# A change to a kernel

A Trainium2 kernel in raw Bass. Each change is traced through the code before it is run; then its result is given, and at the end why.

## The inputs

The reference program's inputs, by name, type and shape:

~~~text
L0_attn_x: float32 [2, 1024, 256]
L0_attn_Wqk: float32 [256, 256]
L0_attn_bqk: float32 [256]
L0_attn_Wv: float32 [256, 256]
L0_attn_bv: float32 [256]
L0_attn_Wu: float32 [256, 256]
L0_attn_bu: float32 [256]
L0_attn_Wo: float32 [256, 256]
L0_attn_bo: float32 [256]
L0_attn_ln_g: float32 [256]
L0_attn_ln_b: float32 [256]
L0_ffn_gate_w: float32 [8, 256]
L0_ffn_w1: float32 [8, 512, 256]
L0_ffn_w2: float32 [8, 256, 512]
L0_ffn_w3: float32 [8, 512, 256]
~~~

## The kernel

This version passes the check below. Parts that the changes do not touch are left out, as marked.

~~~python
import math
from contextlib import ExitStack
import concourse.bass as bass
from concourse import mybir
F32 = mybir.dt.float32
F16 = mybir.dt.float16
I32 = mybir.dt.int32
ALU = mybir.AluOpType
ACT = mybir.ActivationFunctionType
AX = mybir.AxisListType
P = 128
D = 256
KD = D // P
TOKENS = 2048
BATCHES = 2
TT = TOKENS // P
TB = TT // BATCHES
NP = TT // 2
HD = 16
E = 8
I = 512
IC = I // P
TOPK = 2
ST = TOPK * TOKENS // P + E - 1
SPARE = 2 * P
NV = 3
WCOLS = 2 * KD * I + IC * D
W1, W3, W2 = 0, KD * I, 2 * KD * I
AC = E + 4 * D
GATE, WU, WQ, WO = 0, E, E + D, E + 3 * D
SCALE = 64.0
K_SCALE = SCALE
V_SCALE = 2.0 * SCALE
KV_SCALE = 1.0 / K_SCALE
EPS = 1e-5
BIG = 1e30
CH = 4
XM = CH + (TT - CH) // 2
DVE_TURNED = (5, 9, 13)
DVE_LO = 13
NEWTON = 3
RING = 8
GATE_SCALE = 1024.0
EARLY = 5
FEW = 4
PLACES = 16
PAIR_AT = [4 + 3 * p for p in range(NP)]
FIN_AFTER = {PAIR_AT[2 * i + 1] + 4: (2 * i, 2 * i + 2) for i in range(NP // 2)}
ROUTE_WORDS = 3 * TT * E + 2 * TOPK * TT * E + 6 * TT + TOPK * TT + E * TT + 3 * E + E * E \
    + 2 * ST * (E - 1) + 4 * ST
RSQRT_OPS = 2 + 3 * NEWTON
def build(nc, x, wattn, wexp, params, bias_rows, out):
    ctx = ExitStack()
    with ctx:
        def sb(name, shape, dt=F32):
            return ctx.enter_context(nc.sbuf_tensor(name, shape, dt))
        def psum(name):
            return ctx.enter_context(nc.psum_tensor(name, [P, 512], F32))
        def sem(name):
            return ctx.enter_context(nc.semaphore(name))
        def view(base, start, shape, dt=F32):
            n = 1
            for s in shape:
                n *= s
            words = n if dt != F16 else n // 2
            v = base[:, start:start + words]
            if dt != F32:
                v = v.bitcast(dt)
            if len(shape) == 2:
                v = v.rearrange("p (a b) -> p a b", b=shape[1])
            if len(shape) == 3:
                v = v.rearrange("p (a b c) -> p a b c", b=shape[1], c=shape[2])
            return v
        regions = sb("regions", [P, (E + 2) * WCOLS])
        w16 = regions[:, 0:E * WCOLS].bitcast(F16).rearrange("p (e h c) -> p e h c", e=E, h=2)
        attn32 = view(regions, 9 * WCOLS, [KD * AC])
        wa16 = sb("wa16", [P, 2, KD * AC], F16)
        area = sb("area", [P, TT * D])
        xrow16 = sb("xrow16", [P, TT, 2 * D], F16)
        xT = sb("xT", [P, TT, 2 * KD, P], F16)
        kT = xT
        xn32 = sb("xn32", [P, TT, D])
        uT = xn32[:, :, :].rearrange("p t d -> p (t d)")
        qv_bias = regions[0:2, 0:2 * D]
        qv_bias32 = regions[0:2, 2 * D:4 * D]
        qv_bias16 = sb("qv_bias16", [2, 2 * D], F16)
        row_no = sb("row_no", [2, 1])
        o_bias = sb("o_bias", [P, D])
        par = sb("par", [P, 3, KD])
        ident = sb("ident", [P, P], F16)
        strict = sb("strict", [P, P], F16)
        ones = sb("ones", [P, P], F16)
        kv_mask = sb("kv_mask", [P, P])
        rev = sb("rev", [P, E])
        before = sb("before", [P, E, E])
# ... lines 96 to 103 left out
        rstd = sb("rstd", [P, TT])
        m16 = sb("m16", [P, TT, E], F16)
        slot = sb("slot", [P, TOPK * TT], I32)
        slot_lo = sb("slot_lo", [P, TOPK * TT], F16)
# ... lines 108 to 136 left out
        sums16 = xrow16[:, :, :].rearrange("p t c -> p (t c)")
        stage = sums16.bitcast(F32)
        lo_hot = sums16[:, 0:TOPK * TT * P].rearrange("p (n c) -> p n c", c=P)
        rows16 = sums16[:, TOPK * TT * P:TOPK * TT * (P + NV * ST)].rearrange("p (n v s) -> p n v s", v=NV, s=ST)
        xg = [xg_all[:, r, :].rearrange("p (c i) -> p c i", i=P) for r in range(4)]
        hi_hot = xg_all[:, :, :].rearrange("p r c -> p (r c)")[:, 0:TOPK * TT * ST].rearrange(
            "p (n s) -> p n s", s=ST)
        s32 = [view(stage, I * r, [I]) for r in range(2)]
        xgr = [view(stage, I * 6 + D * r, [2 * D], F16) for r in range(FEW)]
        xgr += [view(regions, E * WCOLS + D * (4 + r), [2 * D], F16) for r in range(PLACES)]
        h16 = [view(stage, I * (2 + r), [2, I], F16) for r in range(2)]
        hT = [view(stage, I * (4 + r), [2 * IC, P], F16) for r in range(2)]
        ysb = [view(area, at, [D]) for at in (0, D, 3072, 3072 + D)]
        ysb += [view(regions, E * WCOLS + D * r, [D]) for r in range(RING - 4)]
        bank = [psum(f"bank{i}") for i in range(8)]
        ps_gate, ps_route, ps_total, ps_rows = bank[0], bank[1], bank[4], bank[0]
        ps_k, ps_v, ps_kv = (bank[2], bank[6]), (bank[3], bank[7]), bank[4:6]
        ps_x, ps_u = bank[2:4] + bank[6:8], bank[6:8]
        ps_a, ps_b = bank[0:2], bank[2:4]
        ps_y = bank[4:6]
        ps_c0, ps_c1 = bank[6], bank[7]
        xsplit = nc.dram_tensor("xsplit", [TOKENS, 2 * D], F16, kind="Internal").ap()
        x_first = sem("x_first")
        x_mid = sem("x_mid")
        x_last = sem("x_last")
        attn_loaded = sem("attn_loaded")
        bias_loaded = sem("bias_loaded")
        raw_loaded = [sem(f"raw_loaded{e}") for e in range(E)]
        pool_const = sem("pool_const")
        consts_ready = sem("consts_ready")
        log_scale_set = sem("log_scale_set")
        qv_bias_loaded = sem("qv_bias_loaded")
        bias_hi = sem("bias_hi")
        bias_scaled = sem("bias_scaled")
        bias_lo = sem("bias_lo")
        warm_done = sem("warm_done")
        attn_hi = sem("attn_hi")
        attn_lo = sem("attn_lo")
        w_hi = sem("w_hi")
        w_lo = sem("w_lo")
# ... lines 177 to 188 left out
        route_step = sem("route_step")
# ... lines 190 to 192 left out
        totals_done = sem("totals_done")
        ranks_done = sem("ranks_done")
# ... lines 195 to 227 left out
        y_added = [sem(f"y_added{i}") for i in range(2)]
        u_done = sem("u_done")
        uT_ready = sem("uT_ready")
        gates_ready = sem("gates_ready")
        o_done = sem("o_done")
# ... lines 233 to 244 left out
        fin_ready = sem("fin_ready")
        fin_added = sem("fin_added")
        held = sem("held")
        def wait(eng, semaphore, value):
            if not (isinstance(value, int) and value <= 0):
                eng.wait_ge(semaphore, value)
        def fin(p):
            return uT[:, p * KD * 2 * P:(p + 1) * KD * 2 * P]
        x_tiles = x.rearrange("(t p) d -> p t d", p=P)
        out_pairs = out[0:TOKENS, :].rearrange("(i j p) d -> p i j d", j=2, p=P)
        split_tiles = xsplit.rearrange("(t p) c -> p t c", p=P)
        def place(t):
            return t % FEW if t < 2 * FEW else FEW + t % PLACES
        def visit(t):
            return t // FEW if t < 2 * FEW else (t - 2 * FEW) // PLACES
        def phase(t, back):
            return PAIR_AT.index(t - back) if t - back in PAIR_AT else None
        block = ctx.enter_context(nc.Block())
        @block.sync
        def _(sp):
            sp.dma_start(view(area, 0, [CH, D]), x_tiles[:, 0:CH, :]).then_inc(x_first, 16)
            sp.dma_start(qv_bias[:], bias_rows[0:2 * D].partition_broadcast(2)).then_inc(qv_bias_loaded, 16)
            sp.dma_start(view(area, CH * D, [XM - CH, D]), x_tiles[:, CH:XM, :]).then_inc(x_mid, 16)
            sp.dma_start(view(area, XM * D, [TT - XM, D]), x_tiles[:, XM:TT, :]).then_inc(x_last, 16)
            sp.dma_start(attn32, wattn).then_inc(attn_loaded, 16)
            sp.dma_start(par[:], params).then_inc(bias_loaded, 16)
            sp.dma_start(o_bias[:], bias_rows[2 * D:3 * D].partition_broadcast(P)).then_inc(bias_loaded, 16)
            def load_expert(e):
                sp.dma_start(regions[:, (e + 2) * WCOLS:(e + 3) * WCOLS], wexp[e]).then_inc(raw_loaded[e], 16)
            def store_split(c):
                last = CH * (c + 1)
                sp.wait_ge(xl_ready, min(last, DVE_LO))
                if last > DVE_LO:
                    sp.wait_ge(xl_dve, last - DVE_LO)
                sp.dma_start(split_tiles[:, CH * c:last, :], xrow16[:, CH * c:last, :]).then_inc(split_stored, 16)
            load_expert(0)
            load_expert(1)
            for c in range(TT // CH):
                store_split(c)
                load_expert(2 + c)
            load_expert(E - 2)
            sp.wait_ge(attn_lo, 1 + KD)
            load_expert(E - 1)
            def transpose_k(g):
                sp.wait_ge(kl_ready, 2 * (g + 1))
                sp.dma_start_transpose(kT[:, CH * g:CH * (g + 1), :, :].rearrange("p t c i -> p (t c) i"),
                                       krow[g % 2][:, :, :].rearrange("p t d -> p (t d)")).then_inc(kT_done[g % 2], 16)
            def load_x(t):
                sp.wait_ge(gathered[place(t)], 16 * (visit(t) + 1))
                wait(sp, b_done, t - 3)
                sp.dma_start_transpose(xg[t % 4], xgr[place(t)]).then_inc(xg_loaded[t % 4], 16)
            def turn_h(t):
                sp.wait_ge(hl_ready, t + 1)
                wait(sp, y_done, t - 1)
                sp.dma_start_transpose(hT[t % 2], h16[t % 2][:, :, :].rearrange("p h i -> p (h i)")
                                       ).then_inc(hT_done[t % 2], 16)
            for t in range(3):
# ... lines 302 to 308 left out
            for i in range(2):
                sp.wait_ge(y_added[i], 16 * (1 + (ST + 1 - i) // 2))
            sp.wait_ge(fin_added, 16 * NP)
        @block.gpsimd
        def _(pool):
# ... lines 314 to 317 left out
            g.memset(before[:], 1.0).then_inc(pool_const, 1)
            g.memset(ones[:], 1.0).then_inc(pool_const, 1)
            g.iota(rev[:], pattern=[[-1, E]], base=E, channel_multiplier=0,
                   allow_small_or_imprecise_dtypes=True).then_inc(pool_const, 1)
# ... lines 322 to 349 left out
            pool.wait_ge(qv_bias_loaded, 16)
            g.tensor_scalar(qv_bias[:, 0:D], qv_bias[:, 0:D], SCALE, SCALE, ALU.mult, ALU.add
                            ).then_inc(bias_scaled, 1)
            g.tensor_scalar(qv_bias[:, D:2 * D], qv_bias[:, D:2 * D], SCALE, None, ALU.mult
                            ).then_inc(bias_scaled, 1)
            for t in range(DVE_LO):
# ... lines 356 to 364 left out
            def gather(t):
                if FEW <= t < 2 * FEW:
                    pool.wait_ge(xg_loaded[t % 4], 16)
                if t == 2 * FEW:
                    pool.wait_ge(w_lo, E)
                if t >= 2 * FEW + PLACES:
                    pool.wait_ge(xg_loaded[t % 4], 16 * ((t - PLACES) // 4 + 1))
                g.indirect_dma_start(xgr[place(t)], None, xsplit,
                                     bass.IndirectOffsetOnAxis(ap=row_in[:, t:t + 1], axis=0)
                                     ).then_inc(gathered[place(t)], 16)
# ... lines 375 to 381 left out
            def added_first(t, i):
                return pool.value_load(added_before[0:1, i, t:t + 1], min_val=16, max_val=16 * (ST + 1))
            def add_expert(t):
                pool.wait_ge(y_ready, t + 1)
                for i in range(2):
                    pool.wait_ge(y_added[i], added_first(t, i))
                    pool.sem_inc(held, 1)
                pool.wait_ge(y_added[t % 2], 16 * (1 + t // 2))
                g.indirect_dma_start(out, bass.IndirectOffsetOnAxis(ap=row_out[:, t:t + 1], axis=0),
                                     ysb[t % RING], None, compute_op=ALU.add).then_inc(y_added[t % 2], 16)
            def add_attention(p0, p1, n):
                for i in range(2):
                    pool.wait_ge(y_added[i], 16 * (1 + (n + 1 - i) // 2))
                for p in range(p0, p1):
                    pool.wait_ge(fin_ready, p + 1)
                    g.dma_start(out_pairs[:, p, :, :], fin(p).rearrange("p (j d) -> p j d", d=D),
                                accum_op=ALU.add).then_inc(fin_added, 16)
                for t in range(2 * FEW + PLACES + 3 * p0, min(ST, 2 * FEW + PLACES + 3 * p1)):
                    gather(t)
                pool.wait_ge(fin_added, 16 * p1)
# ... lines 402 to 411 left out
        def _(act):
# ... lines 413 to 417 left out
            def x_hi(t):
                act.wait_ge(xn_ready, t + 1)
                a.activation(xrow16[:, t, 0:D], xn32[:, t, :], ACT.Copy).then_inc(xh_ready, 1)
            def xT_out(t):
                act.wait_ge(x_turned, t + 1)
                a.activation(xT[:, t, :, :].rearrange("p c i -> p (c i)"), ps_x[t % CH][:],
                             ACT.Copy).then_inc(xT_act, 1)
            act.wait_ge(shift_ready, 1)
            for t in range(CH):
                a.activation(xn32[:, t, :], view(area, t * D, [D]), ACT.Identity, bias=shift[:, t:t + 1],
                             scale=rstd[:, t:t + 1]).then_inc(xn_ready, 1)
                x_hi(t)
            for t in range(CH):
                xT_out(t)
            act.wait_ge(attn_loaded, 16)
            a.activation(wa16[:, 0, :], attn32, ACT.Copy, scale=SCALE).then_inc(attn_hi, 1)
            x_hi(CH)
            x_hi(CH + 1)
            x_hi(CH + 2)
            for t in range(CH, TT):
                for more in (2 * t - 1, 2 * t):
                    if more < TT:
                        x_hi(more)
                if t not in DVE_TURNED:
                    xT_out(t)
            def raw(e):
                return regions[:, (e + 2) * WCOLS:(e + 3) * WCOLS]
            def hi(e):
                act.wait_ge(raw_loaded[e], 16)
                a.activation(w16[:, e, 0, :], raw(e), ACT.Copy, scale=SCALE).then_inc(w_hi, 1)
            act.wait_ge(bias_lo, 2)
            hi(0)
            act.wait_ge(gap_ready, 1)
            a.activation(gate2[:], gap_in[:], ACT.Exp, scale=1.0 / SCALE).then_inc(gexp_ready, 1)
            def exps(p):
                if p >= 2:
                    act.wait_ge(kl_ready, p - 1)
                    act.wait_ge(kv_mm, p - 1)
                act.wait_ge(k_done, p + 1)
                a.activation(k32[p % 2].rearrange("p j d -> p (j d)"), ps_k[p % 2][:], ACT.Exp,
                             bias=log_scale[:, 0:1], scale=1.0 / SCALE).then_inc(exps_ready, 1)
                act.wait_ge(v_done, p + 1)
                a.activation(v32[p % 2].rearrange("p j d -> p (j d)"), ps_v[p % 2][:], ACT.Tanh, scale=0.5 / SCALE
                             ).then_inc(exps_ready, 1)
            def k_pair(p):
                return krow[p // 2 % 2][:, 2 * (p % 2):2 * (p % 2) + 2, :]
            def halves(p):
                if p == 4 or p == 6:
                    act.wait_ge(kT_done[p // 2 % 2], 16)
                if p == 2:
                    act.wait_ge(added_ready, 1)
                    act.wait_ge(row_gate_ready, 1)
                act.wait_ge(kv32_ready, 2 * (p + 1))
                a.activation(k_pair(p)[:, :, 0:D], k32[p % 2], ACT.Copy, bias=-SCALE).then_inc(kh_ready, 1)
                a.activation(k32[p % 2], k32[p % 2], ACT.Copy, bias=-SCALE).then_inc(kh_ready, 1)
            def kv_halves(b):
                act.wait_ge(kvm_ready, 2 * (b + 1))
                a.activation(kv16[:, b, 0, :], kvm[:, :, :].rearrange("p c d -> p (c d)"), ACT.Copy
                             ).then_inc(kv_hi, 1)
            def u_out(p):
                act.wait_ge(u_done, p + 1)
                if p == 0:
                    act.wait_ge(bias_loaded, 32)
                for c in range(KD):
                    a.activation(uT[:, (p * KD + c) * 2 * P:(p * KD + c + 1) * 2 * P],
                                 ps_u[p % 2][:, c * 2 * P:(c + 1) * 2 * P], ACT.Identity,
                                 bias=par[:, 0, c:c + 1], scale=1.0 / SCALE).then_inc(uT_ready, 1)
            exps(0)
            hi(1)
            for p in range(4):
                u_out(p)
            halves(0)
            for p in range(4, NP):
                u_out(p)
            exps(1)
            exps(2)
            halves(1)
            act.wait_ge(w_lo, 1)
            hi(2)
            exps(3)
            halves(2)
            act.wait_ge(w_lo, 2)
            hi(3)
            exps(4)
            halves(3)
            kv_halves(0)
            exps(5)
            halves(4)
            act.wait_ge(w_lo, 3)
            hi(4)
            exps(6)
            halves(5)
            exps(7)
            halves(6)
            halves(7)
            a.activation(warm[:], log_scale[:], ACT.Silu).then_inc(warm_done, 1)
            kv_halves(1)
            def silu(t):
                act.wait_ge(a_done, t + 1)
                wait(act, hl_ready, t - 1)
                a.activation(s32[t % 2], ps_a[t % 2][:], ACT.Silu, scale=1.0 / SCALE).then_inc(s_ready, 1)
            def h_hi(t):
                act.wait_ge(h_ready, t + 1)
                wait(act, hT_done[t % 2], 16 * (t // 2))
                a.activation(h16[t % 2][:, 0, :], s32[t % 2], ACT.Copy).then_inc(hh_ready, 1)
            def y_out(t):
                act.wait_ge(y_done, t + 1)
                if t == 0:
                    act.wait_ge(row_gate_ready, 1)
                    for i in range(2):
                        act.wait_ge(kT_done[i], 8 * (TT // CH))
                if t == 4:
                    act.wait_ge(w_lo, 7)
                if t >= RING:
                    act.wait_ge(y_added[t % 2], 16 * (2 + (t - RING) // 2))
                a.activation(ysb[t % RING], ps_y[t % 2][:, 0:D], ACT.Copy, scale=row_gate[:, t:t + 1]
                             ).then_inc(y_ready, 1)
            def u_gates(p):
                if p == 0:
                    act.wait_ge(uT_ready, KD * NP)
                a.activation(fin(p), fin(p), ACT.Silu).then_inc(gates_ready, 1)
            def n_hi(p):
                act.wait_ge(n_ready, 2 * (p + 1))
                if p == 0:
                    for i in range(2):
                        act.wait_ge(kT_done[i], 8 * (TT // CH))
                wait(act, nT_done, p)
                a.activation(n16[:, :, 0:D], n32, ACT.Copy).then_inc(nh_ready, 1)
            def y_norm(p):
                act.wait_ge(nT_done, p + 1)
                wait(act, z_ready, p)
                for c in range(KD):
                    a.activation(yT[:, c, :], ps_c0[:, c * 2 * P:(c + 1) * 2 * P], ACT.Identity,
                                 bias=par[:, 2, c:c + 1], scale=par[:, 1, c:c + 1]).then_inc(yT_ready, 1)
            def z_hi(p):
                act.wait_ge(z_ready, p + 1)
                wait(act, f_done, p)
                a.activation(z16[:, 0, :], z32, ACT.Copy).then_inc(zh_ready, 1)
# ... lines 556 to 574 left out
        def _(dve):
            v = nc.vector
            v.memset(log_scale[:], math.log(SCALE) - 1.0).then_inc(log_scale_set, 1)
            def rsqrt(y, var, ve, sq, eps, done, call):
                n = [RSQRT_OPS * call]
                def link(instruction):
                    n[0] = n[0] + 1
                    instruction.then_inc(done, 1)
                    dve.wait_ge(done, n[0])
# ... lines 584 to 590 left out
            def norm(t0, n, call):
                for t in range(t0, t0 + n):
                    if t == CH:
                        dve.wait_ge(x_mid, 16)
                    if t == XM:
                        dve.wait_ge(x_last, 16)
                    v.bn_stats(stats[:, t, :], area[:, t * D:(t + 1) * D]).then_inc(st_done, 1)
                for t in range(t0, t0 + n):
                    dve.wait_ge(st_done, t + 1)
                    v.bn_aggr(mv[:, t, :], stats[:, t, :]).then_inc(mv_done, 1)
                dve.wait_ge(mv_done, t0 + n)
                rsqrt(rstd[:, t0:t0 + n], mv[:, t0:t0 + n, 1:2].rearrange("p t a -> p (t a)"),
                      newton[:, 0, t0:t0 + n], newton[:, 1, t0:t0 + n], EPS, rstd_done, call)
                v.scalar_tensor_tensor(shift[:, t0:t0 + n], mv[:, t0:t0 + n, 0:1].rearrange("p t a -> p (t a)"),
                                       -1.0, rstd[:, t0:t0 + n], ALU.mult, ALU.mult).then_inc(shift_ready, 1)
            def rows(t0, n):
                for t in range(t0, t0 + n):
                    v.tensor_scalar(xn32[:, t, :], area[:, t * D:(t + 1) * D], rstd[:, t:t + 1], shift[:, t:t + 1],
                                    ALU.mult, ALU.add).then_inc(xn_ready, 1)
            def attn_part(chunks, c0, c1):
                def cols(u):
                    return u.rearrange("p (k c) -> p k c", c=AC)[:, chunks, c0:c1]
                v.scalar_tensor_tensor(cols(wa16[:, 1, :]), cols(attn32), SCALE, cols(wa16[:, 0, :]),
                                       ALU.mult, ALU.subtract).then_inc(attn_lo, 1)
            def x_lo_dve(t):
                dve.wait_ge(xh_ready, t + 1)
                v.tensor_tensor(xrow16[:, t, D:2 * D], xn32[:, t, :], xrow16[:, t, 0:D],
                                ALU.subtract).then_inc(xl_dve, 1)
            def xT_out_dve(t):
                dve.wait_ge(x_turned, t + 1)
                v.tensor_copy(xT[:, t, :, :].rearrange("p c i -> p (c i)"), ps_x[t % CH][:]
                              ).then_inc(xT_dve, 1)
            dve.wait_ge(x_first, 16)
            norm(0, CH, 0)
            norm(CH, TT - CH, 1)
            dve.wait_ge(shift_ready, 2)
            dve.wait_ge(xn_ready, CH)
            rows(CH, TT - CH)
            dve.wait_ge(attn_hi, 1)
            attn_part(slice(0, KD), 0, E)
            for n in range(TT - DVE_LO):
                xT_out_dve(DVE_TURNED[n])
                x_lo_dve(DVE_LO + n)
                if n < KD:
                    attn_part(slice(n, n + 1), E, AC)
            def expert_lo(e):
                dve.wait_ge(w_hi, e + 1)
                v.scalar_tensor_tensor(w16[:, e, 1, :], regions[:, (e + 2) * WCOLS:(e + 3) * WCOLS], SCALE,
                                       w16[:, e, 0, :], ALU.mult, ALU.subtract).then_inc(w_lo, 1)
            def k_map(p):
                dve.wait_ge(exps_ready, 2 * p + 1)
                k = k32[p % 2].rearrange("p j d -> p (j d)")
                v.scalar_tensor_tensor(k, k, SCALE, ps_k[p % 2][:], ALU.min, ALU.max).then_inc(kv32_ready, 1)
            def v_map(p):
                dve.wait_ge(exps_ready, 2 * p + 2)
                vals = v32[p % 2].rearrange("p j d -> p (j d)")
                v.scalar_tensor_tensor(vals, vals, 1.0, ps_v[p % 2][:], ALU.add, ALU.mult).then_inc(kv32_ready, 1)
            def maps(p):
                k_map(p)
                v_map(p)
            def k_lo(p):
                half = krow[p // 2 % 2][:, 2 * (p % 2):2 * (p % 2) + 2, :]
                dve.wait_ge(kh_ready, 2 * (p + 1))
                v.tensor_tensor(half[:, :, D:2 * D], k32[p % 2], half[:, :, 0:D], ALU.subtract).then_inc(kl_ready, 1)
            at = [TT * D - ROUTE_WORDS]
            def tmp(shape):
                n = 1
                for s in shape:
                    n *= s
                at[0] += n
                return view(area, at[0] - n, shape)
            count = [0]
            def chain(instruction, meanwhile=None, t=0):
                count[0] += 1
                instruction.then_inc(route_step, 1)
                if meanwhile:
                    meanwhile(t)
                dve.wait_ge(route_step, count[0])
# ... lines 669 to 680 left out
            def per_tile(u):
                return u.unsqueeze(2).broadcast_to([P, TT, E])
            def per_expert(u):
                return u.unsqueeze(1).broadcast_to([P, TT, E])
            dve.wait_ge(consts_ready, 1)
            dve.wait_ge(scores_done, TT)
            sc = ps_gate[:, 0:TT * E].rearrange("p (t e) -> p t e", e=E)
            chain(v.tensor_reduce(first, sc, AX.X, ALU.max))
            chain(v.tensor_tensor(hit1, sc, per_tile(first), ALU.is_equal))
# ... lines 690 to 698 left out
            chain(v.tensor_tensor(hit2, per_expert(rev[:]), per_tile(i2), ALU.is_equal))
            v.tensor_tensor(m16[:], hit1, hit2, ALU.add).then_inc(mask_ready, 1)
            dve.wait_ge(gexp_ready, 1)
            chain(v.tensor_scalar(ge1, gate2[:], 1.0 / GATE_SCALE, 1.0 / GATE_SCALE, ALU.mult, ALU.add))
# ... lines 703 to 707 left out
            dve.wait_ge(totals_done, 1)
            total = ps_total[:, 0:E]
            chain(v.tensor_tensor(over, total.unsqueeze(2).broadcast_to([P, E, TT]),
                                  step128[:].unsqueeze(1).broadcast_to([P, E, TT]), ALU.is_gt))
# ... lines 712 to 715 left out
            chain(v.scalar_tensor_tensor(dest, per_expert(base), float(P),
                                         ps_route[:, 0:TT * E].rearrange("p (t e) -> p t e", e=E),
                                         ALU.mult, ALU.add))
            chain(v.tensor_tensor(part, hits, dest.rearrange("p t e -> p (t e)").unsqueeze(1).broadcast_to(
# ... lines 720 to 726 left out
            def per_row(u):
                return u.unsqueeze(2).broadcast_to([P, TOPK * TT, ST])
            v.tensor_tensor(hi_hot, per_row(slot_hi[:]), tile128[:].unsqueeze(1).broadcast_to([P, TOPK * TT, ST]),
                            ALU.is_equal).then_inc(hi_hot_ready, 1)
# ... lines 731 to 734 left out
            dve.wait_ge(hi_hot_ready, 1)
            for n, value in enumerate((token1[:], gates16[:, 0, :], gates16[:, 1, :])):
                v.tensor_tensor(rows16[:, :, n, :], hi_hot, per_row(value), ALU.mult).then_inc(rows_ready, 1)
            def expert_tables():
# ... lines 739 to 751 left out
            def row_tables():
                dve.wait_ge(rows_done, 1)
                token = ps_rows[:, 0:ST]
                v.tensor_scalar(row_in[:], token, -1.0, 0.0, ALU.add, ALU.max).then_inc(row_in_ready, 1)
                chain(v.scalar_tensor_tensor(is_pad, token, 0.0, spare1[:, 0:ST], ALU.is_equal, ALU.mult))
                v.scalar_tensor_tensor(row_out[:], token, -1.0, is_pad, ALU.add, ALU.add).then_inc(row_out_ready, 1)
                chain(v.tensor_copy(row_gate[:], ps_rows[:, ST:2 * ST]))
                chain(v.tensor_tensor(row_gate[:], row_gate[:], ps_rows[:, 2 * ST:3 * ST], ALU.add))
                v.tensor_scalar(row_gate[:], row_gate[:], 1.0 / (GATE_SCALE * SCALE), None, ALU.mult
                                ).then_inc(row_gate_ready, 1)
            def kv_blocks(b):
                dve.wait_ge(kv_mm, NP // BATCHES * (b + 1))
                if b > 0:
                    dve.wait_ge(kv_ready, b)
                for c in range(KD):
                    v.tensor_tensor(kvm[:, c, :], ps_kv[c][:, 0:P], kv_mask[:], ALU.mult
                                    ).then_inc(kvm_ready, 1)
            def kv_lo(b):
                dve.wait_ge(kv_hi, b + 1)
                v.tensor_tensor(kv16[:, b, 1, :], kvm[:, :, :].rearrange("p c d -> p (c d)"),
                                kv16[:, b, 0, :], ALU.subtract).then_inc(kv_ready, 1)
            expert_lo(0)
            maps(1)
            row_tables()
            k_lo(0)
            maps(2)
            k_lo(1)
            expert_tables()
            expert_lo(1)
            maps(3)
            k_lo(2)
            expert_lo(2)
            maps(4)
            k_lo(3)
            kv_blocks(0)
            kv_lo(0)
            expert_lo(3)
            maps(5)
            k_lo(4)
            maps(6)
            k_lo(5)
            expert_lo(4)
            maps(7)
            k_lo(6)
            k_lo(7)
            kv_blocks(1)
            kv_lo(1)
            def h_mul(t):
                dve.wait_ge(b_done, t + 1)
                dve.wait_ge(s_ready, t + 1)
                wait(dve, hh_ready, t - 1)
                v.scalar_tensor_tensor(s32[t % 2], ps_b[t % 2][:], 1.0 / SCALE, s32[t % 2],
                                       ALU.mult, ALU.mult).then_inc(h_ready, 1)
            def h_lo(t):
                dve.wait_ge(hh_ready, t + 1)
                v.tensor_tensor(h16[t % 2][:, 1, :], s32[t % 2], h16[t % 2][:, 0, :], ALU.subtract
                                ).then_inc(hl_ready, 1)
# ... lines 809 to 821 left out
            def n_rows(p):
                wait(dve, nl_ready, p)
                for j in range(2):
                    v.tensor_scalar(n32[:, j, :], ps_c1[:, j * D:(j + 1) * D], mv2[:, j, 0:1],
                                    rstd2[:, j:j + 1], ALU.subtract, ALU.mult).then_inc(n_ready, 1)
            def n_lo(p):
                dve.wait_ge(nh_ready, p + 1)
                v.tensor_tensor(n16[:, :, D:2 * D], n32, n16[:, :, 0:D], ALU.subtract
                                ).then_inc(nl_ready, 1)
            def z_mul(p):
                dve.wait_ge(yT_ready, 2 * (p + 1))
                dve.wait_ge(gates_ready, p + 1)
                wait(dve, zl_ready, p)
                v.tensor_tensor(z32, yT[:, :, :].rearrange("p c t -> p (c t)"), fin(p), ALU.mult
                                ).then_inc(z_ready, 1)
            def z_lo(p):
                dve.wait_ge(zh_ready, p + 1)
                v.tensor_tensor(z16[:, 1, :], z32, z16[:, 0, :], ALU.subtract).then_inc(zl_ready, 1)
            def finish(p):
                dve.wait_ge(f_done, p + 1)
                v.scalar_tensor_tensor(fin(p).rearrange("p (j d) -> p j d", d=D),
                                       ps_c0[:, :].rearrange("p (j d) -> p j d", d=D), 1.0 / SCALE,
                                       o_bias[:].unsqueeze(1).broadcast_to([P, 2, D]),
                                       ALU.mult, ALU.add).then_inc(fin_ready, 1)
            for t in range(ST):
# ... lines 847 to 860 left out
                if t < E - EARLY:
                    expert_lo(EARLY + t)
        @block.tensor
        def _(pe):
            mm = nc.tensor.matmul
            PASSES = ((0, 0), (0, 1), (1, 0))
            def turn_x(t):
                if t < DVE_LO:
                    pe.wait_ge(xl_ready, t + 1)
                else:
                    pe.wait_ge(xl_dve, t + 1 - DVE_LO)
                if t >= CH:
                    wait_xT(t - CH)
                for c in range(2 * KD):
                    last = mm(ps_x[t % CH][:, c * P:(c + 1) * P], xrow16[:, t, c * P:(c + 1) * P], ident[:],
                              start=True, stop=True)
                last.then_inc(x_turned, 1)
            def wait_xT(t):
                if t in DVE_TURNED:
                    pe.wait_ge(xT_dve, DVE_TURNED.index(t) + 1)
                else:
                    pe.wait_ge(xT_act, t + 1 - sum(u < t for u in DVE_TURNED))
            def score(t):
                wait_xT(t)
                for k in range(KD):
                    for n, (w, d) in enumerate(PASSES):
                        last = mm(ps_gate[:, t * E:(t + 1) * E], xT[:, t, KD * d + k, :],
                                  wa16[:, w, k * AC + GATE:k * AC + GATE + E],
                                  start=(k == 0 and n == 0), stop=(k == KD - 1 and n == 2))
                last.then_inc(scores_done, 1)
            pe.wait_ge(consts_ready, 1)
            for t in range(TT):
                turn_x(t)
                if t == CH + 2:
                    pe.wait_ge(attn_lo, 1)
                if t >= CH + 2:
                    score(t - CH - 2)
            for t in range(TT - CH - 2, TT):
                score(t)
            def project_pair(p, bank_, bias, col, done):
                wait(pe, kv32_ready, 2 * (p - 1))
                mm(bank_[:], ones[0:2, :], bias.unsqueeze(1).broadcast_to([2, 2, D]), start=True, stop=False)
                for j in range(2):
                    for k in range(KD):
                        for n, (w, d) in enumerate(PASSES):
                            last = mm(bank_[:, j * D:(j + 1) * D], xT[:, 2 * p + j, KD * d + k, :],
                                      wa16[:, w, k * AC + col:k * AC + col + D],
                                      start=False, stop=(j == 1 and k == KD - 1 and n == 2))
                last.then_inc(done, 1)
            def kv_proj(p):
                project_pair(p, ps_k[p % 2], qv_bias16[:, 0:D], WQ, k_done)
                project_pair(p, ps_v[p % 2], qv_bias16[:, D:2 * D], WQ + D, v_done)
            pe.wait_ge(attn_lo, 1 + KD)
            pe.wait_ge(bias_lo, 2)
            kv_proj(0)
            pe.wait_ge(mask_ready, 1)
            for s in range(TT):
                last = mm(ps_total[:, 0:E], ones[:], m16[:, s, :],
                          start=(s == 0), stop=(s == TT - 1))
            last.then_inc(totals_done, 1)
            mm(ps_route[:, 0:TT * E], strict[:], m16[:, :, :].rearrange("p t e -> p (t e)"),
               start=True, stop=False)
            for s in range(1, TT):
                last = mm(ps_route[:, s * E:TT * E], ones[:], m16[:, 0:TT - s, :].rearrange("p t e -> p (t e)"),
                          start=False, stop=(s == TT - 1))
            last.then_inc(ranks_done, 1)
            def kv(p):
                pe.wait_ge(kh_ready, 2 * (p + 1))
                pe.wait_ge(kv32_ready, 2 * (p + 1))
                if p == NP // BATCHES:
                    pe.wait_ge(kvm_ready, KD)
                for j in range(2):
                    start, stop = (2 * p + j) % TB == 0, (2 * p + j) % TB == TB - 1
                    for c in range(KD):
                        last = mm(ps_kv[c][:, 0:P], k32[p % 2][:, j, c * P:(c + 1) * P],
                                  v32[p % 2][:, j, c * P:(c + 1) * P], start=start, stop=stop,
                                  skip_group_check=True)
                last.then_inc(kv_mm, 1)
            def u_proj(p):
                if p >= 2:
                    pe.wait_ge(uT_ready, 2 * (p - 1))
                for c in range(KD):
                    for k in range(KD):
                        at = k * AC + WU + c * P
                        for n, (w, d) in enumerate(PASSES):
                            last = mm(ps_u[p % 2][:, c * 2 * P:(c + 1) * 2 * P].rearrange("p (j i) -> p j i", j=2),
                                      wa16[:, w, at:at + P], xT[:, 2 * p:2 * p + 2, KD * d + k, :],
                                      start=(k == 0 and n == 0), stop=(k == KD - 1 and n == 2))
                last.then_inc(u_done, 1)
            def invert():
                pe.wait_ge(rows_ready, 1 + NV)
                for n in range(TOPK * TT):
                    last = mm(ps_rows[:, 0:NV * ST], lo_hot[:, n, :],
                              rows16[:, n, :, :].rearrange("p v s -> p (v s)"),
                              start=(n == 0), stop=(n == TOPK * TT - 1))
                last.then_inc(rows_done, 1)
            for p in range(NP):
                u_proj(p)
            pe.wait_ge(uT_ready, 2 * NP)
            kv_proj(1)
            for p in range(NP):
                if p + 2 < NP:
                    kv_proj(p + 2)
                if p == 0:
                    invert()
                kv(p)
            def expert_of(t):
                return pe.value_load(tile_expert[0:1, t:t + 1], min_val=0, max_val=E - 1)
            def hidden(t):
                if t < E:
                    pe.wait_ge(w_lo, t + 1)
                e = expert_of(t)
                pe.wait_ge(xg_loaded[t % 4], 16 * (t // 4 + 1))
                for bank_, col, done, taken in ((ps_a[t % 2], W1, a_done, s_ready), (ps_b[t % 2], W3, b_done, h_ready)):
                    wait(pe, taken, t - 1)
                    for k in range(KD):
                        at = col + k * I
                        for n, (w, d) in enumerate(PASSES):
                            last = mm(bank_[:], xg[t % 4][:, KD * d + k, :],
                                      w16[:, bass.ds(e, 1), w, at:at + I].rearrange("p a c -> p (a c)"),
                                      start=(k == 0 and n == 0), stop=(k == KD - 1 and n == 2))
                    last.then_inc(done, 1)
            def down(t):
                e = expert_of(t)
                pe.wait_ge(hT_done[t % 2], 16 * (t // 2 + 1))
                wait(pe, y_ready, t - 1)
                for c in range(IC):
                    at = W2 + c * D
                    for n, (w, d) in enumerate(PASSES):
                        last = mm(ps_y[t % 2][:, 0:D], hT[t % 2][:, IC * d + c, :],
                                  w16[:, bass.ds(e, 1), w, at:at + D].rearrange("p a c -> p (a c)"),
                                  start=(c == 0 and n == 0), stop=(c == IC - 1 and n == 2))
                last.then_inc(y_done, 1)
            def q_kv(p):
                b = p // (NP // BATCHES)
                if p == 0:
                    for i in range(2):
# ... lines 998 to 1000 left out
                for j in range(2):
                    for c in range(KD):
                        for n, (w, d) in enumerate(PASSES):
                            last = mm(ps_c1[:, j * D + c * P:j * D + (c + 1) * P],
                                      kT[:, 2 * p + j, KD * d + c, :], kv16[:, b, w, c * P:(c + 1) * P],
                                      start=(n == 0), stop=(n == 2))
                last.then_inc(o_done, 1)
            def turn(p):
                pe.wait_ge(nl_ready, p + 1)
                wait(pe, fin_ready, p)
                for c in range(KD):
                    for j in range(2):
                        for w in range(2):
                            last = mm(ps_c0[:, c * 2 * P + j * P:c * 2 * P + (j + 1) * P],
                                      n16[:, j, w * D + c * P:w * D + (c + 1) * P], ident[:],
                                      start=(w == 0), stop=(w == 1))
                last.then_inc(nT_done, 1)
            def project(p):
                pe.wait_ge(zl_ready, p + 1)
                for j in range(2):
                    for c in range(KD):
                        at = c * AC + WO
                        for n, (w, d) in enumerate(PASSES):
                            last = mm(ps_c0[:, j * D:(j + 1) * D],
                                      z16[:, d, c * 2 * P + j * P:c * 2 * P + (j + 1) * P],
                                      wa16[:, w, at:at + D],
                                      start=(c == 0 and n == 0), stop=(c == KD - 1 and n == 2))
                last.then_inc(f_done, 1)
            pe.wait_ge(tiles_ready, 1)
            pe.wait_ge(uT_ready, 2 * NP)
            for t in range(ST + 2):
                if phase(t, 0) is not None:
# ... lines 1033 to 1041 left out
def kernel(**inputs):
# ... lines 1043 to 1045 left out
    def get(name):
        return np.ascontiguousarray(inputs["L0_" + name])
    x = get("attn_x")
    shape = x.shape
    rows = [get("ffn_gate_w").T, get("attn_Wu"), get("attn_Wqk"), get("attn_Wv"), get("attn_Wo")]
    wattn = np.concatenate(rows, axis=1).reshape(KD, P, AC).transpose(1, 0, 2).reshape(P, KD * AC)
    def chunks(w):
        e, k, m = w.shape
        return w.reshape(e, k // P, P, m).transpose(0, 2, 1, 3).reshape(e, P, k // P * m)
    wexp = np.concatenate([chunks(get("ffn_w1").transpose(0, 2, 1)), chunks(get("ffn_w3").transpose(0, 2, 1)),
                           chunks(get("ffn_w2").transpose(0, 2, 1))], axis=2)
# ... lines 1057 to 1062 left out
    args = [nc.dram_tensor(n, a.shape, mybir.dt.from_np(a.dtype), kind="ExternalInput").ap()
            for n, a in arrays.items()]
    out = nc.dram_tensor("out", (TOKENS + SPARE, D), F32, kind="ExternalOutput").ap()
# ... lines 1066 to 1069 left out
~~~

## The check

Each version is built for the chip and then run in the instruction-level simulator with its race detector on. The run must end, and the outputs must be finite and agree with the reference within bounds. A version can fail by a data race, a semaphore race, a deadlock, NaN or inf, wrong values, a read of memory that it has not written, or a refusal by the build. The simulator fills memory that was never written with NaN and refuses most reads of bytes that still belong to an earlier tile. The race detector takes semaphore waits and drains, with what follows from them, as order. Queue order serves between TensorE's matmuls and transposes, except in the row-tile case below; on another engine it does not order a compute instruction's write after an earlier compute instruction's read, whatever the distance. It also counts as data races, when nothing orders them, two engines on one PSUM bank and 32-partition quadrant, reads included; two matmuls from different row tiles of one tiling mode into one bank and quadrant; and two Pool instructions in which different Q7 cores both read or both write the same 16 partitions, the cores being counted from each operand's start partition. A wait on an engine's compute instruction covers its earlier compute instructions. Most reads of SBUF or PSUM bytes last written under another tensor's name are refused, padding included.

## Change 1, to the kernel above

~~~diff
--- before.py
+++ after.py
@@ -38,6 +38,7 @@
 XM = CH + (TT - CH) // 2
 DVE_TURNED = (5, 9, 13)
 DVE_LO = 13
+U_EARLY = (10, 12)
 NEWTON = 3
 RING = 8
 GATE_SCALE = 1024.0
@@ -151,7 +152,7 @@
         bank = [psum(f"bank{i}") for i in range(8)]
         ps_gate, ps_route, ps_total, ps_rows = bank[0], bank[1], bank[4], bank[0]
         ps_k, ps_v, ps_kv = (bank[2], bank[6]), (bank[3], bank[7]), bank[4:6]
-        ps_x, ps_u = bank[2:4] + bank[6:8], bank[6:8]
+        ps_x, ps_u = bank[2:4] + bank[6:8], (bank[5], bank[1], bank[6], bank[7])
         ps_a, ps_b = bank[0:2], bank[2:4]
         ps_y = bank[4:6]
         ps_c0, ps_c1 = bank[6], bank[7]
@@ -257,6 +258,8 @@
             return t % FEW if t < 2 * FEW else FEW + t % PLACES
         def visit(t):
             return t // FEW if t < 2 * FEW else (t - 2 * FEW) // PLACES
+        def u_bank(p):
+            return p if p < 2 else 2 + p % 2
         def phase(t, back):
             return PAIR_AT.index(t - back) if t - back in PAIR_AT else None
         block = ctx.enter_context(nc.Block())
@@ -283,7 +286,7 @@
                 store_split(c)
                 load_expert(2 + c)
             load_expert(E - 2)
-            sp.wait_ge(attn_lo, 1 + KD)
+            sp.wait_ge(attn_lo, 1)
             load_expert(E - 1)
             def transpose_k(g):
                 sp.wait_ge(kl_ready, 2 * (g + 1))
@@ -434,12 +437,22 @@
             x_hi(CH)
             x_hi(CH + 1)
             x_hi(CH + 2)
+            def u_out(p):
+                act.wait_ge(u_done, p + 1)
+                if p == 0:
+                    act.wait_ge(bias_loaded, 32)
+                for c in range(KD):
+                    a.activation(uT[:, (p * KD + c) * 2 * P:(p * KD + c + 1) * 2 * P],
+                                 ps_u[u_bank(p)][:, c * 2 * P:(c + 1) * 2 * P], ACT.Identity,
+                                 bias=par[:, 0, c:c + 1], scale=1.0 / SCALE).then_inc(uT_ready, 1)
             for t in range(CH, TT):
                 for more in (2 * t - 1, 2 * t):
                     if more < TT:
                         x_hi(more)
                 if t not in DVE_TURNED:
                     xT_out(t)
+                if t in U_EARLY:
+                    u_out(U_EARLY.index(t))
             def raw(e):
                 return regions[:, (e + 2) * WCOLS:(e + 3) * WCOLS]
             def hi(e):
@@ -474,17 +487,9 @@
                 act.wait_ge(kvm_ready, 2 * (b + 1))
                 a.activation(kv16[:, b, 0, :], kvm[:, :, :].rearrange("p c d -> p (c d)"), ACT.Copy
                              ).then_inc(kv_hi, 1)
-            def u_out(p):
-                act.wait_ge(u_done, p + 1)
-                if p == 0:
-                    act.wait_ge(bias_loaded, 32)
-                for c in range(KD):
-                    a.activation(uT[:, (p * KD + c) * 2 * P:(p * KD + c + 1) * 2 * P],
-                                 ps_u[p % 2][:, c * 2 * P:(c + 1) * 2 * P], ACT.Identity,
-                                 bias=par[:, 0, c:c + 1], scale=1.0 / SCALE).then_inc(uT_ready, 1)
             exps(0)
             hi(1)
-            for p in range(4):
+            for p in range(2, 4):
                 u_out(p)
             halves(0)
             for p in range(4, NP):
@@ -500,8 +505,8 @@
             hi(3)
             exps(4)
             halves(3)
+            exps(5)
             kv_halves(0)
-            exps(5)
             halves(4)
             act.wait_ge(w_lo, 3)
             hi(4)
@@ -623,16 +628,14 @@
             dve.wait_ge(x_first, 16)
             norm(0, CH, 0)
             norm(CH, TT - CH, 1)
+            dve.wait_ge(attn_hi, 1)
+            attn_part(slice(0, KD), 0, AC)
             dve.wait_ge(shift_ready, 2)
             dve.wait_ge(xn_ready, CH)
             rows(CH, TT - CH)
-            dve.wait_ge(attn_hi, 1)
-            attn_part(slice(0, KD), 0, E)
             for n in range(TT - DVE_LO):
                 xT_out_dve(DVE_TURNED[n])
                 x_lo_dve(DVE_LO + n)
-                if n < KD:
-                    attn_part(slice(n, n + 1), E, AC)
             def expert_lo(e):
                 dve.wait_ge(w_hi, e + 1)
                 v.scalar_tensor_tensor(w16[:, e, 1, :], regions[:, (e + 2) * WCOLS:(e + 3) * WCOLS], SCALE,
@@ -783,11 +786,11 @@
             expert_lo(2)
             maps(4)
             k_lo(3)
+            expert_lo(3)
             kv_blocks(0)
-            kv_lo(0)
-            expert_lo(3)
             maps(5)
             k_lo(4)
+            kv_lo(0)
             maps(6)
             k_lo(5)
             expert_lo(4)
@@ -888,11 +891,26 @@
                                   wa16[:, w, k * AC + GATE:k * AC + GATE + E],
                                   start=(k == 0 and n == 0), stop=(k == KD - 1 and n == 2))
                 last.then_inc(scores_done, 1)
+            def u_proj(p):
+                if p >= 4:
+                    pe.wait_ge(uT_ready, 2 * (p - 1))
+                for c in range(KD):
+                    for k in range(KD):
+                        at = k * AC + WU + c * P
+                        for n, (w, d) in enumerate(PASSES):
+                            last = mm(ps_u[u_bank(p)][:, c * 2 * P:(c + 1) * 2 * P].rearrange("p (j i) -> p j i", j=2),
+                                      wa16[:, w, at:at + P], xT[:, 2 * p:2 * p + 2, KD * d + k, :],
+                                      start=(k == 0 and n == 0), stop=(k == KD - 1 and n == 2))
+                last.then_inc(u_done, 1)
             pe.wait_ge(consts_ready, 1)
             for t in range(TT):
+                if t == CH:
+                    wait_xT(CH - 1)
+                    pe.wait_ge(attn_lo, 1)
+                    u_proj(0)
                 turn_x(t)
-                if t == CH + 2:
-                    pe.wait_ge(attn_lo, 1)
+                if t == CH + 3:
+                    u_proj(1)
                 if t >= CH + 2:
                     score(t - CH - 2)
             for t in range(TT - CH - 2, TT):
@@ -910,14 +928,15 @@
             def kv_proj(p):
                 project_pair(p, ps_k[p % 2], qv_bias16[:, 0:D], WQ, k_done)
                 project_pair(p, ps_v[p % 2], qv_bias16[:, D:2 * D], WQ + D, v_done)
-            pe.wait_ge(attn_lo, 1 + KD)
             pe.wait_ge(bias_lo, 2)
             kv_proj(0)
+            u_proj(2)
             pe.wait_ge(mask_ready, 1)
             for s in range(TT):
                 last = mm(ps_total[:, 0:E], ones[:], m16[:, s, :],
                           start=(s == 0), stop=(s == TT - 1))
             last.then_inc(totals_done, 1)
+            pe.wait_ge(uT_ready, 2 * len(U_EARLY))
             mm(ps_route[:, 0:TT * E], strict[:], m16[:, :, :].rearrange("p t e -> p (t e)"),
                start=True, stop=False)
             for s in range(1, TT):
@@ -936,17 +955,6 @@
                                   v32[p % 2][:, j, c * P:(c + 1) * P], start=start, stop=stop,
                                   skip_group_check=True)
                 last.then_inc(kv_mm, 1)
-            def u_proj(p):
-                if p >= 2:
-                    pe.wait_ge(uT_ready, 2 * (p - 1))
-                for c in range(KD):
-                    for k in range(KD):
-                        at = k * AC + WU + c * P
-                        for n, (w, d) in enumerate(PASSES):
-                            last = mm(ps_u[p % 2][:, c * 2 * P:(c + 1) * 2 * P].rearrange("p (j i) -> p j i", j=2),
-                                      wa16[:, w, at:at + P], xT[:, 2 * p:2 * p + 2, KD * d + k, :],
-                                      start=(k == 0 and n == 0), stop=(k == KD - 1 and n == 2))
-                last.then_inc(u_done, 1)
             def invert():
                 pe.wait_ge(rows_ready, 1 + NV)
                 for n in range(TOPK * TT):
@@ -954,7 +962,7 @@
                               rows16[:, n, :, :].rearrange("p v s -> p (v s)"),
                               start=(n == 0), stop=(n == TOPK * TT - 1))
                 last.then_inc(rows_done, 1)
-            for p in range(NP):
+            for p in range(3, NP):
                 u_proj(p)
             pe.wait_ge(uT_ready, 2 * NP)
             kv_proj(1)
~~~

### Trace

1. Hunks in order.
 - Constant `U_EARLY = (10, 12)`.
 - `ps_u` becomes banks 5, 1, 6, 7. New `u_bank(p)` gives 0, 1, 2, 3, 2, 3, 2, 3 for p = 0..7.
 - SP: the wait on `attn_lo` before `load_expert(E - 1)` drops from 3 to 1.
 - ACT: `u_out` moves above the turning loop and is called there for pairs 0 and 1. The later loop covers 2 and 3. `exps(5)` moves ahead of `kv_halves(0)`.
 - DVE: one `attn_part(slice(0, KD), 0, AC)` precedes `rows`, and the split parts go. `expert_lo(3)` precedes `kv_blocks(0)`, and `kv_lo(0)` follows `k_lo(4)`.
 - PE: `u_proj(0)` runs at t = 4, `u_proj(1)` at t = 7, `u_proj(2)` after `kv_proj(0)`, the rest from 3. The wait on `attn_lo` 3 goes, and a wait on `uT_ready` 4 precedes `ps_route`.

2. Count of `attn_lo`. One call now increments it once, so the total is 1 where it was 3. The printed waiters are SP (1) and PE at t == CH (1), so no printed wait asks for 3. The single part covers both chunks and columns 0..1031, so 1 means all of `wa16[:, 1, :]`.

3. Does `load_expert(7)` overwrite `attn32` too early? It writes `regions[:, 9 * WCOLS:10 * WCOLS]`, where `attn32` sits. ACT reads `attn32` before `attn_hi`. DVE waits on `attn_hi`, reads it, and increments `attn_lo`. SP's wait on 1 therefore follows both reads.

4. Can the earlier `dve.wait_ge(attn_hi, 1)` close a cycle? ACT reaches `attn_hi` after four rows, `x_hi(0..3)` and `xT_out(0..3)`. Those need `shift_ready` 1 from `norm(0, CH, 0)`, and `x_turned` 4. PE's `turn_x(0..3)` wait only for `xl_ready` up to 4, which concerns tiles that ACT normalised. PE's new wait on `attn_lo` comes after those four turns. `x_hi(4)`, the first to need `rows`, follows `attn_hi` on ACT. No printed line makes a loop.

5. Operands of `u_proj(0)`. `wait_xT(3)` is `xT_act >= 4`, so tiles 0..3 of `xT` are written. `attn_lo` 1 covers low weights, and high ones through `attn_hi`. Pair 0 reads tiles 0 and 1, and pair 1 at t = 7 reads 2 and 3. Both are covered.

6. Does `u_out` overwrite live `xn32`? `uT` is a view of `xn32`. `u_out(0)` writes words 0..511 (tiles 0, 1), and `u_out(1)` words 512..1023 (tiles 2, 3). Readers are ACT's `x_hi` and the low-half work for t < 13 on Pool, whose lines are partly left out but whose `xl_ready` count `turn_x` uses as its gate. PE runs `turn_x(3)` with `xl_ready >= 4` before `u_proj(0)`; ACT waits `u_done` 1 or 2. The Pool reads are ordered before these writes. ACT's own reads feed `xh_ready`, which the low half subtracts from, so the same chain carries them back to ACT. DVE's `x_lo_dve` touches only tiles 13..15. The name stays `xn32`, so no renamed read arises.

7. Banks of the early pairs. Bank 5 has no earlier printed user. Its next user is `ps_kv[1]` in `kv(0)`, after `pe.wait_ge(uT_ready, 2 * NP)`. Bank 1's next user is `ps_route`, after `uT_ready >= 4`, which is exactly both ACT reads of pairs 0 and 1. `ps_gate` is bank 0 and `ps_x` banks 2, 3, 6, 7, so score and turn do not meet them.

8. Banks 6 and 7. `u_proj(2)` writes bank 6, last read by `xT_out(14)`; `u_proj(3)` writes bank 7, last read by `xT_out(15)`. The last scores perform `wait_xT(14)` and `wait_xT(15)` (`xT_act >= 13`), and PE passes them before `kv_proj(0)`. Pair 4 returns to bank 6 and waits `uT_ready >= 6`, i.e. pair 2 read out; pair 7 waits 12, i.e. pairs 0..5. Each reuse matches. Within a bank, the c = 1 start clears bits only, as the Trainium skill's PSUM page states, and the c = 0 group has finished by then.

9. `kv_proj(0)` without the wait on 3. Banks 2 and 3 were last read for tiles 12 (ACT) and 13 (DVE). The scores wait `xT_act` and `xT_dve` 3 for them. Weights follow from `attn_lo` 1 at t = 4, and `bias_lo` remains.

10. Progress through the turning loop. ACT at t = 10 asks `u_done` 1: PE issued `u_proj(0)` before `turn_x(4)`, and `x_turned` 11 is already met. At t = 12 it asks 2, issued after `turn_x(7)`. DVE's `x_lo_dve(13)` needs `xh_ready` 14, which ACT gives in its t = 7 trip, before `u_out(0)`. PE's wait on `uT_ready` 4 relies on calls inside ACT's loop, ahead of `gap_ready` and `exps(0)`. No cycle.

11. Later pairs. ACT does `u_out(2)`, `u_out(3)` after `hi(1)`, needing `u_done` 3 and 4. PE issues pair 3 after the ranks, and pair 4 waits for `u_out(2)`. `u_out(4..7)` follow in order. The total is 16, which PE and `u_gates` expect. `bias_loaded` 32 is still awaited at p = 0, on the same queue.

12. The kv reorder. `exps(5)` needs `kl_ready` 4, `kv_mm` 4, `k_done` 6. `halves(3)` on ACT precedes it; DVE's `k_lo(3)` gives 4; PE runs `kv_proj(5)` (needs `kv32_ready` 8) and then `kv(3)`. DVE's `expert_lo(3)` needs `w_hi` 4 from `hi(3)`, already past. `kv_blocks(0)` needs `kv_mm` 4, `maps(5)` needs `exps_ready` 12 from `exps(5)`. `kv_halves(0)` needs `kvm_ready` 2, ahead of `maps(5)` on DVE. `k_lo(4)` needs `kh_ready` 10 from `halves(4)`, then `kv_lo(0)` has `kv_hi` 1. `kv(4)` needs `halves(4)` and `kvm_ready` 2. Every increment has a reachable producer.

13. Data in that reorder. `k32[1]` is rewritten by `exps(5)` only after `kl_ready` 4 and `kv_mm` 4. `kvm` stays until `kv_blocks(1)`, which waits `kv_ready` 1 from the moved `kv_lo(0)`. PE's next write to banks 4 and 5 waits `kvm_ready` 2.

14. Forecast. The riskiest new access is ACT's early write of `uT` over `xn32` tiles 0..3, closed by `xl_ready` in `turn_x` followed by `u_done`; bank 1 is closed by `pe.wait_ge(uT_ready, 2 * len(U_EARLY))`. Nothing printed fails. A pass is expected.

Verdict before the run: it passes the check (chance of passing: 89 in 100).

### Result

The version passed the check. It also gave the right result on a Trainium2 chip.

## Why change 1 passed

A near version failed with a data race:

~~~text
PsumBankConflict: PSUM bank conflict (core 0): DVE READ(bank1) and the earlier PE WRITE(bank1) both use PSUM bank 1, partitions 0-31, and nothing orders them: the earlier instruction is PE instruction #254 and engine DVE is only synchronized with PE instructions through #238.
Prior Instruction I-3410 :  PE Matmult out=[dt.float32@bank1_set+120:[[512, 128], [1, 8]]] in=[dt.float16@m16_set:[[128, 128], [1, 8]], dt.float16@ones_set:[[128, 128], [1, 128]]] start_tensor_calc=False stop_tensor_calc=True tile_size=(128, 128) tile_position=(0, 0)  update:S[ranks_done]++1
[cut]
~~~

From that version to this one (the hunks that bear on the fault; 4 others are left out):

~~~diff
--- before.py
+++ after.py
@@ -150,7 +151,7 @@
         ysb += [view(regions, E * WCOLS + D * r, [D]) for r in range(RING - 4)]
         bank = [psum(f"bank{i}") for i in range(8)]
-        ps_gate, ps_route, ps_total, ps_rows = bank[0], bank[1], bank[1][:, TT * E:(TT + 1) * E], bank[0]
+        ps_gate, ps_route, ps_total, ps_rows = bank[0], bank[1], bank[4], bank[0]
         ps_k, ps_v, ps_kv = (bank[2], bank[6]), (bank[3], bank[7]), bank[4:6]
-        ps_x, ps_u = bank[2:4] + bank[6:8], bank[4:8]
+        ps_x, ps_u = bank[2:4] + bank[6:8], (bank[5], bank[1], bank[6], bank[7])
         ps_a, ps_b = bank[0:2], bank[2:4]
         ps_y = bank[4:6]
@@ -931,7 +934,8 @@
             pe.wait_ge(mask_ready, 1)
             for s in range(TT):
-                last = mm(ps_total, ones[:], m16[:, s, :],
+                last = mm(ps_total[:, 0:E], ones[:], m16[:, s, :],
                           start=(s == 0), stop=(s == TT - 1))
             last.then_inc(totals_done, 1)
+            pe.wait_ge(uT_ready, 2 * len(U_EARLY))
             mm(ps_route[:, 0:TT * E], strict[:], m16[:, :, :].rearrange("p t e -> p (t e)"),
                start=True, stop=False)
~~~

The risk is bank sharing on PE, ACT and DVE once pairs 0 and 1 of `u_proj` run during the turning. They go to banks 5 and 1. Bank 1 is `ps_route`'s bank, and `pe.wait_ge(uT_ready, 2 * len(U_EARLY))` (4, two increments per pair) makes both ACT reads finish before the route matmuls write it. Bank 5 is next written by `kv(0)`, behind `pe.wait_ge(uT_ready, 2 * NP)`.

The near version placed the totals in bank 1 too: `bank[1][:, TT * E:(TT + 1) * E]`. DVE waits `totals_done` and reads `total`, while PE goes straight on to the `ps_route` matmuls in the same bank. The message shows that: a DVE read of bank 1 against the PE matmul that updates `ranks_done`, with DVE synchronized only to an earlier PE instruction. The DVE instruction is not named; likely it is the `over` comparison on `total`.

The passing version has `ps_total` in `bank[4]`, so that read and the rank matmuls use different banks. The deciding rule, that two engines may not share a bank and 32-partition quadrant unordered even at disjoint columns, stands in the check and on the PSUM page. What the new `uT_ready` wait alone prevents was not run.

The trace in hindsight. The forecast was right. Step 7 decided it, by giving the next user of banks 5 and 1 and the waits before them. It did not look at `ps_total`, in `bank[4]`, which the near version had in bank 1; step 13's banks 4 and 5 concern `ps_kv` only. Step 6 rests partly on left-out Pool lines for the low halves; the pass supports its `xl_ready` chain in the simulator, and the chip run gave the right result. The `attn_lo` count in step 2 and the progress arguments in steps 4, 10 and 12 are settled by the run ending.

To carry over. When matmul outputs move to other PSUM banks, list every reader and writer of each bank by engine, and require that semaphore waits or drains, with what follows from them, order a PE write and another engine's read in one bank and 32-partition quadrant, even where their columns are disjoint.
